# A change to a kernel

A Trainium2 kernel in raw Bass. Each change is traced through the code before it is run; then its result is given, and at the end why.

## The inputs

From the reference program:

~~~python
kernel_name = 'mk_pixart_seq_d2_seqx_r8_2d73e1'
~~~

The reference program's inputs, by name, type and shape:

~~~text
x: float32 [2, 512, 128]
cond_1024: float32 [2, 128]
ctx_1024: float32 [2, 77, 128]
L0_xcond_W_mod: float32 [128, 768]
L0_xcond_b_mod: float32 [768]
L0_xcond_W_qkv: float32 [128, 384]
L0_xcond_b_qkv: float32 [384]
L0_xcond_W_proj: float32 [128, 128]
L0_xcond_b_proj: float32 [128]
L0_xcond_W_qc: float32 [128, 128]
L0_xcond_b_qc: float32 [128]
L0_xcond_W_kvc: float32 [128, 256]
L0_xcond_b_kvc: float32 [256]
L0_xcond_W_cproj: float32 [128, 128]
L0_xcond_b_cproj: float32 [128]
L0_xcond_W_mlp1: float32 [128, 512]
L0_xcond_b_mlp1: float32 [512]
L0_xcond_W_mlp2: float32 [512, 128]
L0_xcond_b_mlp2: float32 [128]
L1_xcond_w_ada: float32 [128, 1152]
L1_xcond_b_ada: float32 [1152]
L1_xcond_w_qkv: float32 [128, 384]
L1_xcond_b_qkv: float32 [384]
L1_xcond_w_so: float32 [128, 128]
L1_xcond_b_so: float32 [128]
L1_xcond_w_q: float32 [128, 128]
L1_xcond_b_q: float32 [128]
L1_xcond_w_kv: float32 [128, 256]
L1_xcond_b_kv: float32 [256]
L1_xcond_w_co: float32 [128, 128]
L1_xcond_b_co: float32 [128]
L1_xcond_w_m1: float32 [128, 1024]
L1_xcond_b_m1: float32 [1024]
L1_xcond_w_m2: float32 [512, 128]
L1_xcond_b_m2: float32 [128]
~~~

## The kernel

This version passes the check below. Parts that the changes do not touch are left out, as marked.

~~~python
from contextlib import ExitStack
import numpy as np
import concourse.bass as bass
from concourse import mybir
ALU = mybir.AluOpType
ACT = mybir.ActivationFunctionType
F32 = mybir.dt.float32
BF16 = mybir.dt.bfloat16
AX_X = mybir.AxisListType.X
B, N, C, S = 2, 512, 128, 77
H, D = 16, 8
P = 128
NT = N // P
SHIFT, WIN = 32, 64
SCALE = float(np.float32(1.0) / np.sqrt(np.float32(D)))
EPS = 1e-6
BIG = 3.0e38
ROWS = 9 * D
G = 4
NG = H // G
HH = 8
HEADS = B * H
UNITS = B * NG * NT
LOOK = G + 3
STEPS = HEADS + LOOK + 2
T_OUT = UNITS // B + LOOK + 2
WINDOWS = "S0 S1 V0 S2 V1 T0 S3 V2 T1 S4 V3 T2 S5 V4 T3 oT S6 V5 T4 out S7 T5 lnT qc".split()
WINDOWS_LATE = {0: ("V6",), 1: ("V7", "T6"), 2: ("T7",)}
NQ, HALF = 4, 256
ARRIVE = ({"oT": -1, "out": 1, "lnT": 3, "qc": 5}, {"oT": 2, "out": 3, "lnT": 4, "qc": 5})
HALVES = B * NT * 2
QUAD = 32
SLOTS, DV = 16, D + 1
# ... lines 34 to 50 left out
OUTS = [("wproj", 1, 1, (0, 2)), ("wcproj", 1, 3, None), ("wmlp2", NC_, 4, (0, 5)),
        ("wso", 1, 6, (1, 2)), ("wco", 1, 8, (1, 5)), ("wm2", NC_, 9, (1, 8))]
GATES = [(0, 2), (0, 5), (1, 2), (1, 5), (1, 8)]
def rooms_in_turns():
    ring = {"M": ["M0", "M1"], "X": ["X0", "X1"], "W": ["W0", "W1"], "Y": ["X0", "X1", "M1"]}
    count, used, turn = {kind: 0 for kind in ring}, {}, {}
    def use(kind, *key):
        if kind in ring:
            room = ring[kind][count[kind] % len(ring[kind])]
            count[kind] += 1
        else:
            room = kind
        turn[key] = (room, used.get(room, 0))
        used[room] = used.get(room, 0) + 1
# ... lines 65 to 68 left out
    for layer in range(2):
# ... lines 70 to 79 left out
        else:
            for b in range(B):
                if b:
                    use("M", "lnT", 3, 1)
                for c in range(NQ):
# ... lines 85 to 90 left out
                use("M1", "mT", 1, b)
        if layer == 0:
# ... lines 93 to 96 left out
            for t in range(STEPS):
                j = t - LOOK - 1
                for q in range(NT):
                    if t < HEADS:
                        use("Y", "max", t, q)
                    if q < 2 and 0 <= t - LOOK < UNITS:
                        use("W", "sT", 0, t - LOOK, q)
                    if q == 1 and t % G == 0 and 1 <= t // G <= B * NG:
                        use("Y", "mT", 0, t // G - 1)
                    if q == 2 and j % NT == 0 and 0 <= j < UNITS:
                        use("M0", "pv", 0, j // NT)
                if t == 1:
# ... lines 109 to 117 stand in the diff
        else:
            def window(item):
                u = int(item[1]) if item[1:].isdigit() else None
                if u is None:
                    use("X", *{"oT": ("oT", 2, 0), "out": ("out", 3, 0), "lnT": ("lnT", 4, 0), "qc": ("qc", 1, 0)}[item])
                elif item[0] == "S":
                    for half in range(2):
                        use("W", "sT", 1, u, half)
                else:
                    use(*(("M0", "pv") if item[0] == "V" else ("M1", "pvT")), 1, u)
            for item in WINDOWS:
                window(item)
        for e in range(-1, HALVES + 3):
# ... lines 131 to 133 left out
                for item in WINDOWS_LATE.get(e, ()):
                    window(item)
            if 1 <= e <= HALVES:
                for part in range(2):
                    use("X", "pT", layer, e - 1, part)
            if e % 2 == 0 and 1 <= e // 2 <= B * NT:
# ... lines 140 to 146 stand in the diff
                                  (11, "M1", ("oT", 2 * layer + 1, 0)), (13, "M1", ("out", 3 * layer + 1, 0)),
                                  (15, "M1", ("lnT", 3 * layer + 2, 0))):
                if e == at:
                    use(room, *key)
            if e > HALVES:
                for c in (0, 1) if e == HALVES + 1 else (2, 3):
# ... lines 153 to 155 left out
        use("M", "oT", 2 * layer + 1, 1)
# ... lines 157 to 168 left out
def build(nc, ins, out):
    with ExitStack() as ctx:
# ... lines 171 to 174 left out
        def each(name, n=B):
            return [sem(f"{name}{i}") for i in range(n)]
        bank = {"X0": 0, "X1": 1, "W0": 2, "W1": 4, "M0": 6, "M1": 7}
# ... lines 178 to 180 left out
        def room(*key):
# ... lines 182 to 185 left out
        def open_room(pe, *key):
# ... lines 187 to 189 left out
            return room(*key)
        def filled(ins_, *key):
            ins_.then_inc(full[TURN[key][0]], 1)
        def read_room(eng, *key):
            r, t = TURN[key]
            eng.wait_ge(full[r], t + 1)
            return room(*key)
        def freed(ins_, *key):
            ins_.then_inc(free[TURN[key][0]], 1)
        def wait_full(eng, *key):
            r, t = TURN[key]
            eng.wait_ge(full[r], t + 1)
        def wait_read(eng, *key):
            r, t = TURN[key]
            eng.wait_ge(free[r], t + 1)
# ... lines 205 to 210 left out
        W = {}
# ... lines 212 to 215 left out
        for name, width in (("wqkv0", 3 * C), ("wproj", C), ("wqc0", C), ("wkv0", 2 * C),
# ... lines 217 to 223 left out
        wqkF = left[:, :, :].rearrange("p k n -> p (k n)")[:, 0:2 * NQ * P]            .rearrange("p (n c j e) -> p n c j e", n=2, c=NQ, j=NQ)
        vecsF = pr[0:NV, 0, 0:NQ * P].rearrange("r (c j e) -> r c j e", c=NQ, j=NQ)
        colsF = sb("colsF", [P, NQ, NV])
# ... lines 227 to 257 left out
        hT = sb("hT", [P, B, N])
        qf = sb("qf", [P, B, N])
        kf = xhat[:, :, :, :].rearrange("p b i c -> p b (i c)")
        res = sb("res", [P, B, 2, N])
        qp = sb("qp", [P, B, 3, N], BF16)
        kp = sb("kp", [P, B, 3, N], BF16)
        oraw = qp[:, :, :, :].rearrange("p b j t -> p (b j t)").bitcast(F32)[:, 0:2 * N]\
            .rearrange("p (k t) -> p k t", k=2)
        QS = [sb(f"QS{b}", [P, H, N], BF16) for b in range(B)]
        KS = [sb(f"KS{b}", [P, H, N], BF16) for b in range(B)]
        QF, KF = [KS[n][:, :, :].rearrange("p h t -> p (h t)").bitcast(F32)
                  .rearrange("p (b c t) -> p b c t", b=B, c=NQ) for n in range(2)]
        V = sb("V", [P, B, NT, H, DV])
        old = QS[1][:, :, :].rearrange("p h t -> p (h t)").bitcast(F32)
        VW = old[:, 0:B * NT * H * 2 * DV].rearrange("p (b i h w e) -> p b i h w e", b=B, i=NT, h=H, w=2)
# ... lines 273 to 278 stand in the diff
        mres = sb("mres", [G * NT, P])
        mparts = sb("mparts", [G * NT, 2, 3, P], BF16)
        big = sb("big", [P, 2, NT * N])
        pT = big
        pcT = [big[0:S, :, :].rearrange("p k (h t) -> p k h t", h=H),
               QS[0][0:S, :, :].rearrange("p h t -> p (h t)").bitcast(F32).rearrange("p (k h t) -> p k h t", k=2, h=H)]
        gT = big[:, :, :].rearrange("p b (c t) -> p b c t", c=NC_)
        rden = sb("rden", [P, 2, SLOTS])
        rdenw = sb("rdenw", [WIN, 2, H, 2])
        o = res[:, :, 0, :].rearrange("p b (i c) -> p b i c", c=C)
        oT = res[:, :, 1, :]
# ... lines 290 to 295 left out
        scr_q = nc.dram_tensor("scr_q", [B, 3 * D, H * N], BF16, kind="Internal").ap()
        scr_k = nc.dram_tensor("scr_k", [B, 5, D, H * N], BF16, kind="Internal").ap()
        s_x = each("x_loaded")
# ... lines 299 to 301 left out
        s_w = {n: sem(f"loaded_{n}") for n in W}
# ... lines 303 to 309 left out
        s_gw = each("gated_weights", len(OUTS))
# ... lines 311 to 315 left out
        s_stat = each("ln_stats")
        s_mv = each("ln_mean_var")
        s_ve = each("ln_var_eps")
        s_rstd = each("ln_rstd")
        s_hat = each("ln_normed")
        s_qsplit = each("q_split_steps")
        s_kres = each("k_rest_ready")
        s_kmid = each("k_second_part_ready")
        s_parts = each("parts_ready")
        s_scr = each("scratch_written")
        s_stack = [each(f"stack_loaded{b}_", NG) for b in range(B)]
        s_ms = sem("max_split_steps")
        s_mrow = [sem("max_rows_loaded_a"), sem("max_rows_loaded_b")]
        s_rden = sem("denominator_inverted")
        s_xb = each("x_with_bias")
# ... lines 331 to 337 left out
        s_nb = sem("negbig_set")
        s_mh = sem("minus_half_set")
        s_wqk = sem("wqk_ready")
        s_fz = sem("row_group_blanks_set")
        s_vwz = sem("window_v_blanks_set")
        s_blank = sem("blank_v_set")
# ... lines 344 to 349 stand in the diff
        def load_x(eng, b):
            eng.dma_start(x[:, b, 0:NT - 1, :], ins["x"][b, SHIFT:SHIFT + (NT - 1) * P, :]
                          .rearrange("(i p) c -> p i c", p=P)).then_inc(s_x[b], 16)
            eng.dma_start(x[0:P - SHIFT, b, NT - 1, :], ins["x"][b, SHIFT + (NT - 1) * P:N, :]).then_inc(s_x[b], 16)
            eng.dma_start(x[P - SHIFT:P, b, NT - 1, :], ins["x"][b, 0:SHIFT, :]).then_inc(s_x[b], 16)
# ... lines 355 to 360 stand in the diff
            eng.dma_start(dst, src).then_inc(s_w[name], 16)
        def load_vecs(eng, loaded, *names):
            for name in names:
                if name == "cond":
                    src, rows = ins["cond_1024"], B
                else:
                    src = ins[name[:2] + "_xcond" + name[2:]].rearrange("(r c) -> r c", c=C)
                    rows = src.shape[0]
                eng.dma_start(vecs[VECS[name]:VECS[name] + rows, :], src).then_inc(loaded, 16)
        def scratch_out(sp, b):
            sp.wait_ge(s_parts[b], 2)
            sp.dma_start(scr_q[b].rearrange("(j d) (h t) -> (d h) j t", j=3, h=H),
                         qp[:, b, :, :]).then_inc(s_scr[b], 16)
            for first, n in ((0, 3), (3, 2)):
                sp.dma_start(scr_k[b, first:first + n].rearrange("i d (h t) -> (d h) i t", h=H),
                             kp[:, b, 0:n, :]).then_inc(s_scr[b], 16)
        def stack_in(sp, b, g):
            sp.wait_ge(s_scr[b], 48)
            w = G * N
            rows = scr_q[b][:, g * w:(g + 1) * w]
            sp.dma_start(QS[b][0:ROWS, G * g:G * (g + 1), :].rearrange("r h t -> r (h t)"),
                         bass.AP(rows.tensor, rows.offset, [[H * N, 3 * D], [0, 3], [1, w]])
                         ).then_inc(s_stack[b][g], 16)
            rows = scr_k[b].rearrange("p d n -> (p d) n")[0:3 * D, g * w:(g + 1) * w]
            sp.dma_start(KS[b][0:ROWS, G * g:G * (g + 1), :].rearrange("r h t -> r (h t)"),
                         bass.AP(rows.tensor, rows.offset, [[H * N, 3 * D], [D * H * N, 3], [1, w]])
# ... lines 387 to 393 left out
        def window_max_rows(sp, b):
            wait_read(sp, "mT", 1, b)
            for j in range(NQ):
                sp.dma_start(QF[QUAD * j + D:QUAD * j + DV, b, :, :].rearrange("o c (i t) -> o (c i) t", t=P),
                             mneg[H * j:H * (j + 1), b, :]).then_inc(s_mwrow[b], 16)
        def pv_done(eng, k):
            n, kt = divmod(k, NT)
            if kt == NT - 1:
                wait_full(eng, "pv", 0, n)
            else:
                eng.wait_ge(s_pvd, n * (NT - 1) + kt + 1)
        def constant_rows(sp):
            sp.wait_ge(s_const, 5)
            for b in range(B):
                for r in range(3):
                    sp.dma_start(KS[b][ROWS + r:ROWS + r + 1, :, :].rearrange("r h (i t) -> r (h i) t", t=P),
                                 krow[:, r * P:(r + 1) * P].unsqueeze(1).broadcast_to([1, H * NT, P]))\
                        .then_inc(s_konst, 16)
        @block.sync
        def _(sp):
# ... lines 414 to 418 left out
            for name, key in (("wkv0", "W_kvc"), ("wproj", "W_proj"), ("wqc0", "W_qc"), ("wcproj", "W_cproj"),
# ... lines 420 to 425 left out
            for g in range(NG):
                stack_in(sp, 0, g)
            for n, (b, g) in enumerate(groups):
                max_rows(sp, b, G * g, G, n, n % 2, s_mrow[n % 2], 3 * (n + 1))
                if n == 0:
                    scratch_out(sp, 1)
                if n < NG:
                    stack_in(sp, 1, n)
                if n == NG:
# ... lines 435 to 439 left out
            for b in range(B):
# ... lines 441 to 443 left out
                sp.dma_start(out[b, SHIFT + (NT - 1) * P:N, :], x[0:P - SHIFT, b, NT - 1, :]).then_inc(s_out, 16)
# ... lines 445 to 447 left out
        def _(pool):
# ... lines 449 to 454 left out
            pool.affine_select(out=mask16[:, :], in_=mask16[:, :], compare_op=ALU.is_ge, fill=0.0, base=0,
                               pattern=[[-D, H]], channel_multiplier=1).then_inc(s_const, 1)
            pool.wait_ge(s_const, 3)
            pool.affine_select(out=mask16[:, :], in_=mask16[:, :], compare_op=ALU.is_ge, fill=0.0, base=D - 1,
                               pattern=[[D, H]], channel_multiplier=-1).then_inc(s_const, 1)
            pool.memset(krow[:, :], 1.0).then_inc(s_const, 1)
            pool.memset(vecsF[:, :, :, D:DV], 1.0).then_inc(s_fz, 1)
            pool.memset(vecsF[:, :, :, DV:QUAD], 0.0).then_inc(s_fz, 1)
            pool.memset(V[:, :, :, :, D:DV], 1.0).then_inc(s_ones, 1)
            pool.memset(vc[:, :, :, :, D:DV], 1.0).then_inc(s_ones, 1)
# ... lines 465 to 467 left out
            def permute_qk():
                pool.wait_ge(s_w["wqkv0"], 16)
                for n in range(2):
                    pool.tensor_copy(wqk[:, n * C:(n + 1) * C].rearrange("p (d h) -> p d h", h=H),
                                     W["wqkv0"][:, n * C:(n + 1) * C].rearrange("p (h d) -> p d h", d=D))\
                        .then_inc(s_wqk, 1)
            def spread_qk():
                pool.wait_ge(s_w["wqkv1"], 16)
                for n in range(2):
                    pool.memset(wqkF[:, n, :, :, D:QUAD], 0.0).then_inc(s_wqk, 1)
                    pool.tensor_copy(wqkF[:, n, :, :, 0:D], W["wqkv1"][:, n * C:(n + 1) * C]
                                     .rearrange("p (c j d) -> p c j d", c=NQ, j=NQ)).then_inc(s_wqk, 1)
            def window_v_blanks():
                pool.wait_ge(s_blank, 3)
                pool.tensor_copy(VW.rearrange("p b i h w e -> p (b i h) (w e)"),
                                 blank[:, :].unsqueeze(1).broadcast_to([P, B * NT * H, 2 * DV])).then_inc(s_vwz, 1)
            def split_k(b):
                wait_read(pool, "qkv", 0, b, "k")
                pool.tensor_tensor(res[:, b, 1, :], kf[:, b, :], kp[:, b, 0, :], ALU.subtract).then_inc(s_kres[b], 1)
                pool.wait_ge(s_kmid[b], 1)
                pool.tensor_tensor(kp[:, b, 2, :], res[:, b, 1, :], kp[:, b, 1, :], ALU.subtract)\
# ... lines 489 to 495 stand in the diff
                            wait_read(pool, "gates", gk // 4)
                            if b == 0:
                                pool.wait_ge(s_gw[n], chunks + 1)
                            for c in range(chunks):
                                pool.tensor_tensor(gw[n, b][:, c * C:(c + 1) * C], W[name][:, c * C:(c + 1) * C],
                                                   gates[:, gk, :], ALU.mult).then_inc(s_gw[n], 1)
                            wait_read(pool, "wide", row // 4)
                            pool.tensor_tensor(gb[:, n, b, :], wide[:, row, :], gates[:, gk, :], ALU.mult)\
# ... lines 504 to 509 left out
            def add_bias(n, b):
                pool.wait_ge(s_gw[n], gw_done(n))
                pool.wait_ge(s_hat[b], n + 1)
                pool.tensor_tensor(x[:, b, :, :], x[:, b, :, :],
                                   gb[:, n, b, :].unsqueeze(1).broadcast_to([P, NT, C]), ALU.add)\
                    .then_inc(s_xb[b], 1)
            def ctx_blocks(layer):
# ... lines 517 to 520 left out
                for b in range(B):
                    pool.tensor_tensor(kblk[:, b, :, :], kcT[:, layer, b, :].unsqueeze(1).broadcast_to([P, H, S]),
                                       mask16[:, :].unsqueeze(2).broadcast_to([P, H, S]), ALU.mult)\
# ... lines 524 to 537 left out
            for n in (1, 2):
                for b in range(B):
                    ln_rstd(n, b)
                    add_bias(n, b)
                    if n == 1 and b == 0:
                        wait_full(pool, "pv", 0, B * NG - 1)
# ... lines 544 to 551 left out
            for e in range(HALVES):
# ... lines 553 to 557 left out
                pool.tensor_tensor(diff[:, k, :].rearrange("p (h s) -> p h s", s=S),
                                   sc[:, k, :].rearrange("p (h s) -> p h s", s=S),
                                   top[:, k, :, 0:1].broadcast_to([P, HH, S]), ALU.subtract).then_inc(s_diff, 1)
                pool.wait_ge(s_ex, HALVES + 2 * (e + 1))
                pool.tensor_tensor(pr[:, k, :], pr[:, k, :], taken[:, k, :], ALU.mult).then_inc(s_pr, 1)
                if e == ARRIVE[1]["out"]:
                    ln_rstd(4, 1)
                if e == ARRIVE[1]["out"] + 2:
# ... lines 566 to 572 left out
        def _(act):
# ... lines 574 to 576 left out
            def ln_out(n, b):
                ps = read_room(act, "lnT", n, b)
# ... lines 579 to 587 left out
                freed(ins_, "lnT", n, b)
            def k_out(b):
                ps = read_room(act, "qkv", 0, b, "k")
                c = VECS["L0_b_qkv"] + 1
                act.activation(kf[:, b, :], ps, ACT.Identity, bias=cols_dh[:, c:c + 1])
                freed(act.activation(kp[:, b, 0, :], ps, ACT.Identity, bias=cols_dh[:, c:c + 1]), "qkv", 0, b, "k")
# ... lines 594 to 596 left out
            def window_k_out(b):
                r = VECS["L1_b_qkv"] + 1
                for c in range(NQ):
                    ps = read_room(act, "qkv", 1, b, "k", c)
                    freed(act.activation(KF[:, b, c, :], ps, ACT.Identity, bias=colsF[:, c, r:r + 1]),
                          "qkv", 1, b, "k", c)
            def exp_sT(u):
                if u >= 2:
                    pv_done(act, u - 2)
                for half in range(2):
                    ps = read_room(act, "sT", 0, u, half)
                    freed(act.activation(pT[:, u % 2, 1024 * half:1024 * (half + 1)], ps, ACT.Exp),
                          "sT", 0, u, half)
            def exp_window(u):
                if u >= 2:
                    wait_full(act, "pv", 1, u - 2)
                for half in range(2):
                    ps = row_groups(read_room(act, "sT", 1, u, half))
                    freed(act.activation(pT[:, u % 2, N * half:N * (half + 1)].rearrange("p (j n) -> p j n", j=2),
                                         ps, ACT.Exp), "sT", 1, u, half)
            def pv_out(kind, layer, n):
                ps = read_room(act, kind, layer, n)
                if n >= 2:
                    wait_full(act, kind + "T", layer, n - 2)
                wide_ = HALF if (kind, layer) == ("pv", 1) else N
                freed(act.activation(oraw[:, n % 2, 0:wide_], ps[:, 0:wide_], ACT.Copy), kind, layer, n)
            def oT_out(m, b):
                ps = read_room(act, "oT", m, b)
                ins_ = act.activation(oT[:, b, :], ps, ACT.Copy)
                freed(ins_, "oT", m, b)
            for layer in range(2):
# ... lines 628 to 637 left out
                if layer == 0:
                    for n in range(3):
                        ps = read_room(act, "wide", n)
                        k = min(4, len(WIDE) - 4 * n)
                        freed(act.activation(wide[:, 4 * n:4 * n + k, :],
                                             ps[:, 0:k * C].rearrange("p (k c) -> p k c", c=C), ACT.Copy), "wide", n)
                    ps = read_room(act, "ctxT")
                    freed(act.activation(ctxT[:, :, :], ps[:, 0:2 * B * S].rearrange("p (l n) -> p l n", l=2), ACT.Copy),
                          "ctxT")
                    for l2 in range(2):
                        ps = read_room(act, "kc", l2)
                        c = VECS["L0_b_kvc" if l2 == 0 else "L1_b_kv"]
                        freed(act.activation(kcT[:, l2, :, :], ps[:, 0:B * S].rearrange("p (b s) -> p b s", b=B),
                                             ACT.Identity, bias=cols[:, c:c + 1]), "kc", l2)
                    for n in range(3):
                        ps = read_room(act, "gates", n)
                        k = min(4, len(GATES) * B - 4 * n)
                        freed(act.activation(gates[:, 4 * n:4 * n + k, :],
                                             ps[:, 0:k * C].rearrange("p (k c) -> p k c", c=C), ACT.Copy), "gates", n)
# ... lines 657 to 672 stand in the diff
                        if u:
                            pv_out("pv", 1, u - 1)
                    oT_out(2, 0)
                    exp_window(6)
                    pv_out("pv", 1, 5)
                    exp_window(7)
                    ln_out(4, 0)
                for e in range(HALVES + 4):
# ... lines 681 to 686 left out
                    if layer == 1 and e < HALVES:
                        ps = read_room(act, "sc", 1, e)
# ... lines 689 to 691 left out
                        freed(act.activation(sc[:, k, :].rearrange("p (a n) -> p a n", a=2),
                                             ps.rearrange("p (a n) -> p a n", a=2)[:, :, 0:HH * S // 2], ACT.Copy),
                              "sc", 1, e)
                        if e == 0:
                            pv_out("pv", 1, 6)
                        if e == 1:
                            pv_out("pv", 1, 7)
# ... lines 699 to 710 left out
                    if 0 <= f < HALVES:
# ... lines 712 to 714 left out
                        for part in range(2):
                            ps = read_room(act, "pT", layer, f, part)
                            h0 = HH * (f % 2) + 4 * part
                            freed(act.activation(pcT[layer][:, s % 2, h0:h0 + 4, :],
                                                 ps[0:S, :].rearrange("p (h t) -> p h t", t=P), ACT.Copy),
                                  "pT", layer, f, part)
# ... lines 721 to 728 stand in the diff
                        oT_out(2 * layer + 1, 0)
                    if e == 16:
                        ln_out(3 * layer + 2, 0)
                for b in range(B):
                    if b:
                        oT_out(2 * layer + 1, 1)
                        ln_out(3 * layer + 2, 1)
                    for c in range(NC_):
                        ps = read_room(act, "mlp", layer, b, c)
# ... lines 738 to 745 left out
                        freed(ins_, "mlp", layer, b, c)
        @block.vector
        def _(dve):
            state = {"rden": 0, "ms": 0}
# ... lines 750 to 764 left out
            def ln_norm(n, b):
                dve.wait_ge(s_rstd[b], n + 1)
                for i in range(NT):
                    last = dve.tensor_scalar(xhat[:, b, i, :], x[:, b, i, :], mv[:, b, i, 0:1], rstd[:, b, i:i + 1],
                                             ALU.subtract, ALU.mult)
                last.then_inc(s_hat[b], 1)
            def q_out(b):
                c = VECS["L0_b_qkv"]
                ps = read_room(dve, "qkv", 0, b, "q")
                dve.tensor_scalar(qf[:, b, :], ps, cols_dh[:, c:c + 1], SCALE, ALU.add, ALU.mult)
                freed(dve.tensor_scalar(qp[:, b, 0, :], ps, cols_dh[:, c:c + 1], SCALE, ALU.add, ALU.mult),
# ... lines 776 to 783 left out
            def window_q_out(b):
                r = VECS["L1_b_qkv"]
                for c in range(NQ):
                    ps = read_room(dve, "qkv", 1, b, "q", c)
                    freed(dve.tensor_scalar(QF[:, b, c, :], ps, colsF[:, c, r:r + 1], SCALE, ALU.add, ALU.mult),
                          "qkv", 1, b, "q", c)
            def window_v_out(b):
                ps = read_room(dve, "qkv", 1, b, "v")
                if b == 0:
                    dve.wait_ge(s_vwz, 1)
                for w in range(2):
                    own = slice(w * WIN, (w + 1) * WIN)
                    ins_ = dve.tensor_tensor(VW[own, b, :, :, w, 0:D],
                                             ps[own, :].rearrange("p (i h d) -> p i h d", i=NT, d=D),
                                             wide[own, BV[1], :].rearrange("p (h d) -> p h d", d=D).unsqueeze(1)
                                             .broadcast_to([WIN, NT, H, D]), ALU.add)
                freed(ins_, "qkv", 1, b, "v")
            def v_out(b):
                layer = 0
                ps = read_room(dve, "qkv", layer, b, "v")
# ... lines 804 to 806 left out
                for i in range(NT):
                    ins_ = dve.tensor_tensor(V[:, b, i, :, 0:D],
                                             ps[:, i * C:(i + 1) * C].rearrange("p (h d) -> p h d", h=H),
                                             wide[:, BV[layer], :].rearrange("p (h d) -> p h d", d=D), ALU.add)
                freed(ins_, "qkv", layer, b, "v")
            def split_max(n, rows, key):
                k = state["ms"]
                slot = n % 2
                ps = read_room(dve, *key)[0:rows, 0:P]
                if n >= 2:
                    dve.wait_ge(s_mrow[slot], 48 * (n // 2))
                dve.tensor_scalar(mparts[0:rows, slot, 0, :], ps, -1.0, None, ALU.mult).then_inc(s_ms, 1)
                dve.wait_ge(s_ms, k + 1)
                ins_ = dve.scalar_tensor_tensor(out=mres[0:rows, :], in0=ps, scalar=-1.0,
                                                in1=mparts[0:rows, slot, 0, :], op0=ALU.mult, op1=ALU.subtract)
                freed(ins_, *key)
# ... lines 823 to 827 left out
                state["ms"] = k + 3
            def divide(key, dst, ni, nh):
                ps = read_room(dve, *key).rearrange("p (i h e) -> p i h e", i=ni, e=QUAD)
                k = state["rden"]
                r = rden[:, k % 2, :].rearrange("p (i h) -> p i h", i=ni)
                dve.reciprocal(r, ps[:, :, :, D]).then_inc(s_rden, 1)
                state["rden"] = k + 1
# ... lines 835 to 840 stand in the diff
                ps = read_room(dve, "out", n, b)
                dve.wait_ge(s_xb[b], n + 1)
                ins_ = dve.tensor_tensor(x[:, b, :, :], ps.rearrange("p (i c) -> p i c", c=C), x[:, b, :, :], ALU.add)
                freed(ins_, "out", n, b)
            def mod_out(layer):
                ps = read_room(dve, "mods", layer)
                c = VECS["L0_b_mod" if layer == 0 else "L1_b_ada"]
                k = MODS[layer]
                freed(dve.tensor_tensor(mod[layer][:, :, :], ps[:, 0:B * k].rearrange("p (k b) -> p k b", b=B),
                                        cols[:, c:c + k].unsqueeze(2).broadcast_to([P, k, B]), ALU.add),
# ... lines 851 to 860 left out
            for w in range(2):
                dve.memset(blank[w * WIN:(w + 1) * WIN, DV * w + D:DV * (w + 1)], 1.0).then_inc(s_blank, 1)
# ... lines 863 to 872 left out
            dve.tensor_copy(vecs_dh[:, :].rearrange("r (d h) -> r d h", h=H),
                            vecs[:, :].rearrange("r (h d) -> r d h", d=D)).then_inc(s_dh, 1)
            dve.tensor_copy(vecsF[:, :, :, 0:D],
                            vecs[:, :].rearrange("r (c j d) -> r c j d", c=NQ, j=NQ)).then_inc(s_dh, 1)
            for b in range(B):
                ln_norm(0, b)
            ps = read_room(dve, "vecs")
            dve.tensor_copy(cols[:, :], ps[:, 0:NV])
            dve.tensor_copy(cols_dh[:, :], ps[:, 64:64 + NV])
            freed(dve.tensor_copy(colsF[:, :, :], ps[:, 128:128 + 64 * NQ].rearrange("p (c r) -> p c r", c=NQ)[:, :, 0:NV]),
                  "vecs")
            dve.wait_ge(s_ht, 1)
            dve.scalar_tensor_tensor(out=silu2[:, :], in0=half_tanh[:, :], scalar=1.0, in1=cols[:, VECS["cond"]:NV],
                                     op0=ALU.add, op1=ALU.mult).then_inc(s_sil, 1)
            dve.wait_ge(s_sil, 1)
            dve.tensor_scalar(silu_c[:, :], silu2[:, :], 0.5, None, ALU.mult).then_inc(s_sil, 1)
            mod_out(0)
            def qc_out(layer, b):
                c = VECS["L0_b_qc" if layer == 0 else "L1_b_q"]
                ps = read_room(dve, "qc", layer, b)
                freed(dve.tensor_scalar(qf[:, b, :], ps, cols[:, c:c + 1], SCALE, ALU.add, ALU.mult), "qc", layer, b)
            def reduce_windows(b):
                for i in range(NT):
                    for half in range(2):
                        ps = row_groups(read_room(dve, "maxw", b, i, half))
                        freed(dve.tensor_reduce(mxw[:, b, 2 * half:2 * half + 2, :, i],
                                                ps.rearrange("p j (c k) -> p j c k", k=WIN), AX_X, ALU.max),
                              "maxw", b, i, half)
                ps = read_room(dve, "mT", 1, b)
                freed(dve.tensor_scalar(mneg[:, b, :], ps[0:H * NT, 0:P], -1.0, None, ALU.mult), "mT", 1, b)
            def divide_window(u):
                b, i = steps[u]
                ps = read_room(dve, "pvT", 1, u)[0:WIN, :].rearrange("p (h q) -> p h q", q=QUAD)[:, :, 0:2 * DV]\
                    .rearrange("p h (w e) -> p h w e", e=DV)
                r = rdenw[:, u % 2, :, :]
                dve.reciprocal(r, ps[:, :, :, D]).then_inc(s_rdenw, 1)
                dve.wait_ge(s_rdenw, u + 1)
                freed(dve.tensor_tensor(ow[b][:, i, :, :].rearrange("p w (h d) -> p h w d", d=D), ps[:, :, :, 0:D],
                                        r.unsqueeze(3).broadcast_to([WIN, H, 2, D]), ALU.mult), "pvT", 1, u)
            def gate_mul(b, c):
                v = VECS["L1_b_m1"] + NC_ + c
                ps = read_room(dve, "mlpb", b, c)
                wait_read(dve, "mlp", 1, b, c)
                freed(dve.scalar_tensor_tensor(out=gT[:, b, c, :], in0=ps[:, 0:N], scalar=cols[:, v:v + 1],
                                               in1=sa[b][c % 2], op0=ALU.add, op1=ALU.mult), "mlpb", b, c)
            for layer in range(2):
# ... lines 919 to 929 left out
                else:
# ... lines 931 to 933 left out
                    for c in range(B):
                        dve.tensor_scalar(chat[:, c, :], ctxt[:, c, :], cmv[:, c, 0:1], crstd[:, c:c + 1],
                                          ALU.subtract, ALU.mult).then_inc(s_chat, 1)
                if layer == 0:
                    for b in range(B):
                        v_out(b)
                    for l2 in range(2):
                        ps = read_room(dve, "vc", l2)
                        for b in range(B):
                            ins_ = dve.tensor_tensor(vc[:, l2, b, :, 0:D],
                                                     ps[0:S, b * C:(b + 1) * C].rearrange("p (h d) -> p h d", d=D),
                                                     wide[0:S, BVC[l2], :].rearrange("p (h d) -> p h d", d=D), ALU.add)
                        freed(ins_, "vc", l2)
                if layer == 0:
                    for t in range(STEPS):
                        n, hh = divmod(t, G)
                        if t < HEADS and hh == 0 and n >= 3:
                            wait_full(dve, "mT", 0, n - 3)
                        for q in range(NT):
                            if t < HEADS:
                                ps = read_room(dve, "max", t, q)
                                freed(dve.tensor_reduce(mx[:, n % 3, NT * hh + q:NT * hh + q + 1], ps, AX_X, ALU.max),
                                      "max", t, q)
                            if q == 1 and hh == 0 and 1 <= n <= B * NG:
                                split_max(n - 1, G * NT, ("mT", 0, n - 1))
                        if t == 1:
# ... lines 960 to 967 stand in the diff
                        if t == T_OUT + 3:
                            ln_norm(1, 0)
                        if t == T_OUT + 7:
                            qc_out(0, 0)
                else:
                    for u in range(NT):
# ... lines 974 to 980 left out
                for e in range(HALVES + 4):
                    k = e % 2
                    if layer == 0 and e < HALVES:
                        ps = read_room(dve, "sc", 0, e)
# ... lines 985 to 991 left out
                        freed(dve.tensor_tensor(
                            sc[:, k, :].rearrange("p (a h s) -> p a h s", a=2, s=S), pv3,
                            cmax[:, k, :].rearrange("p (a h) -> p a h", a=2).unsqueeze(3)
                            .broadcast_to([P, 2, HH // 2, S]), ALU.subtract), "sc", 0, e)
# ... lines 996 to 1016 left out
                    if e >= 5 and e % 2:
                        s = (e - 5) // 2
                        b, i = steps[s]
                        divide(("pvcT", layer, s), o_view(b, i, 1, 0, H), 1, H)
                    if layer == 1 and e in (1, 2):
                        divide_window(5 + e)
                    if e == ARRIVE[layer]["out"]:
                        residual(3 * layer, 1)
                        ln_stats(3 * layer + 1, 1)
                    if e == ARRIVE[layer]["out"] + 1:
                        ln_norm(3 * layer + 1, 1)
                    if e == ARRIVE[layer]["qc"]:
# ... lines 1029 to 1049 left out
        def _(pe):
# ... lines 1051 to 1056 left out
            def qk(b):
                if b == 0:
                    pe.wait_ge(s_w["wqkv0"], 16)
# ... lines 1060 to 1065 left out
            def window_qk(b):
# ... lines 1067 to 1069 left out
                for c in range(NQ):
# ... lines 1071 to 1081 left out
            def o_turn(m, b, *last_pv):
                ps = open_room(pe, "oT", m, b)
                wait_read(pe, *last_pv)
                if m == 2:
                    for i in range(NT):
                        for w in range(2):
                            t0 = i * P + w * WIN
                            last = pe.transpose(ps[:, t0:t0 + WIN], ow[b][:, i, w, :], ident[0:WIN, 0:WIN])
                else:
                    for i in range(NT):
                        last = pe.transpose(ps[:, i * P:(i + 1) * P], o[:, b, i, :], ident[:, :])
# ... lines 1093 to 1099 stand in the diff
                for i in range(NT):
                    last = pe.matmul(ps[:, i * C:(i + 1) * C], oT[:, b, i * P:(i + 1) * P], gw[n, b][:, :],
                                     start=True, stop=True)
                filled(last, "out", n, b)
            def mlp_out(n, b):
                ps = open_room(pe, "out", n, b)
# ... lines 1106 to 1119 left out
            for c in range(NQ):
# ... lines 1121 to 1123 left out
            def wide_rows(n):
                ps = open_room(pe, "wide", n)
                for k in range(4 * n, min(4 * n + 4, len(WIDE))):
                    r = WIDE_ROW[k]
                    last = pe.matmul(ps[:, (k % 4) * C:(k % 4 + 1) * C],
                                     ident[0:NV, r:r + 1].broadcast_to([NV, P]), vecs[:, :],
                                     start=True, stop=True)
                filled(last, "wide", n)
            def mod_columns(layer):
                ps = open_room(pe, "mods", layer)
                pe.wait_ge(s_w[f"wmod{layer}"], 16)
# ... lines 1135 to 1138 left out
            def gate_rows(n):
                ps = open_room(pe, "gates", n)
                for k in range(4 * n, min(4 * n + 4, len(GATES) * B)):
                    (gl, gi), b = GATES[k // B], k % B
                    pe.wait_ge(s_mod, gl + 1)
                    last = pe.matmul(ps[:, (k % 4) * C:(k % 4 + 1) * C],
                                     mod[gl][:, gi, b:b + 1].broadcast_to([P, P]), ident[:, :], start=True, stop=True)
# ... lines 1146 to 1150 left out
            def max_L0(j, q):
                b, h = divmod(j, H)
                if q == 0 and h % G == 0:
                    pe.wait_ge(s_stack[b][h // G], 32)
# ... lines 1155 to 1157 left out
            def sT_L0(j, half):
                n, kt = divmod(j, NT)
                b, g = groups[n]
# ... lines 1161 to 1164 left out
                for t in range(2):
                    h = G * g + 2 * half + t
                    last = pe.matmul(ps[:, t * N:(t + 1) * N], KS[b][0:ROWS + 3, h, kt * P:(kt + 1) * P],
                                     QS[b][0:ROWS + 3, h, :], start=True, stop=True)
                filled(last, "sT", 0, j, half)
            def pv_L0(j):
                n, kt = divmod(j, NT)
                b, g = groups[n]
                ps = open_room(pe, "pv", 0, n) if kt == 0 else room("pv", 0, n)
# ... lines 1174 to 1177 left out
                for hh in range(G):
                    last = pe.matmul(ps[QUAD * hh:QUAD * hh + DV, :], V[:, b, kt, G * g + hh, :],
                                     pT[:, j % 2, hh * N:(hh + 1) * N], start=(kt == 0), stop=(kt == NT - 1))
                if kt == NT - 1:
                    filled(last, "pv", 0, n)
                else:
                    last.then_inc(s_pvd, 1)
            def pv_turn(kind, layer, n):
                ps = open_room(pe, kind + "T", layer, n)
                wait_read(pe, kind, layer, n)
                for i in range(NT):
                    if (kind, layer) == ("pv", 1):
                        last = pe.transpose(ps[0:WIN, i * P:(i + 1) * P], oraw[:, n % 2, i * WIN:(i + 1) * WIN], ident[:, :])
                    else:
                        last = pe.transpose(ps[:, i * P:(i + 1) * P], oraw[:, n % 2, i * P:(i + 1) * P], ident[:, :])
                filled(last, kind + "T", layer, n)
# ... lines 1194 to 1246 left out
            def window(item):
# ... lines 1248 to 1257 left out
                if stage == "S":
                    if i == 0:
                        pe.wait_ge(s_mwrow[b], 16 * NQ)
                    for half in range(2):
                        ps = row_groups(open_room(pe, "sT", 1, u, half))
                        for c in range(NQ):
                            for j in range(2):
                                for w in range(2):
                                    t0, q0 = i * P + w * WIN, QUAD * (2 * half + j)
# ... lines 1267 to 1270 left out
                elif stage == "V":
                    ps = open_room(pe, "pv", 1, u)
# ... lines 1273 to 1276 left out
                    for h in range(H):
                        c, j = divmod(h, NQ)
                        p0 = HALF * j + WIN * c
                        last = pe.matmul(ps[QUAD * j:QUAD * j + 2 * DV, c * WIN:(c + 1) * WIN],
                                         VW[:, b, i, h, :, :].rearrange("p w e -> p (w e)"),
                                         pT[:, u % 2, p0:p0 + WIN], start=True, stop=True)
                    filled(last, "pv", 1, u)
                else:
                    pv_turn("pv", 1, u)
            def qc(layer, b):
                ps = open_room(pe, "qc", layer, b)
                pe.wait_ge(s_w[f"wqc{layer}"], 16)
                wait_read(pe, "lnT", 3 * layer + 1, b)
                filled(pe.matmul(ps, W[f"wqc{layer}"][:, :], hT[:, b, :], start=True, stop=True), "qc", layer, b)
            def mlp_in(layer, b, c):
                name = "wmlp1" if layer == 0 else "wm1"
                w = W[name]
                pe.wait_ge(s_w[name], 16)
# ... lines 1295 to 1302 left out
            for layer in range(2):
# ... lines 1304 to 1315 left out
                if layer == 0:
# ... lines 1317 to 1321 left out
                    for l2, src in enumerate((chat, ctxt)):
                        for b in range(B):
                            last = pe.transpose(ps[:, (l2 * B + b) * S:(l2 * B + b + 1) * S], src[:, b, :], ident[0:S, 0:S])
                    filled(last, "ctxT")
                    wait_read(pe, "ctxT")
                    for l2 in range(2):
                        w = W[f"wkv{l2}"]
                        ps = open_room(pe, "kc", l2)
                        pe.wait_ge(s_w[f"wkv{l2}"], 16)
# ... lines 1331 to 1336 left out
                    for t in range(STEPS):
                        j = t - LOOK - 1
                        for q in range(NT):
                            if t < HEADS:
                                max_L0(t, q)
                            if q < 2 and 0 <= t - LOOK < UNITS:
                                sT_L0(t - LOOK, q)
                            if q == 1 and t % G == 0 and 1 <= t // G <= B * NG:
                                n = t // G - 1
                                mx_turn(("mT", 0, n), mx[:, n % 3, :], G * NT, "max", t - 1, NT - 1)
                            if q == 2 and 0 <= j < UNITS:
                                pv_L0(j)
                        if t == 1:
# ... lines 1350 to 1359 stand in the diff
                            ln_T(1, 0)
                        if t == T_OUT + 7:
                            qc(0, 0)
                else:
                    for item in WINDOWS:
                        window(item)
                for e in range(-1, HALVES + 3):
                    if e + 1 < HALVES:
                        cross_scores(layer, e + 1)
                    if layer == 1:
                        for item in WINDOWS_LATE.get(e, ()):
                            window(item)
                    if 1 <= e <= HALVES:
                        cross_turn(layer, e - 1)
                    if e % 2 == 0 and 1 <= e // 2 <= B * NT:
# ... lines 1375 to 1382 stand in the diff
                        ln_T(3 * layer + 1, 1)
                    if e == ARRIVE[layer]["qc"]:
                        qc(layer, 1)
                    if e == 11:
                        o_turn(2 * layer + 1, 0, "pvcT", layer, NT - 1)
                    if e == 13:
# ... lines 1389 to 1394 left out
                o_turn(2 * layer + 1, 1, "pvcT", layer, B * NT - 1)
# ... lines 1396 to 1410 left out
def kernel(**inputs):
# ... lines 1412 to 1421 left out
    out = nc.dram_tensor("out_0_dram", (B, N, C), _mybir.dt.float32, kind="ExternalOutput").ap()
# ... lines 1423 to 1425 left out
~~~

## The check

Each version is built for the chip and then run in the instruction-level simulator with its race detector on. The run must end, and the outputs must be finite and agree with the reference within bounds. A version can fail by a data race, a semaphore race, a deadlock, NaN or inf, wrong values, a read of memory that it has not written, or a refusal by the build. The simulator fills memory that was never written with NaN and refuses most reads of bytes that still belong to an earlier tile.

## Change 1, to the kernel above

~~~diff
--- before.py
+++ after.py
@@ -109,9 +109,7 @@
                     use("M0", "mods", 1)
                 elif t < 4:
                     use("M0", "gates", max(t - 1, 0))
-                if j > 0 and j % NT == 0:
-                    use("Y", "pvT", 0, j // NT - 1)
-                for at, key in ((T_OUT, ("oT", 0, 0)), (T_OUT + 2, ("out", 0, 0)),
+                for at, key in ((T_OUT + 2, ("out", 0, 0)),
                                 (T_OUT + 5, ("lnT", 1, 0)), (T_OUT + 7, ("qc", 0, 0))):
                     if t == at:
                         use("Y", *key)
@@ -140,7 +138,9 @@
                 use("M0", "pvc", layer, e // 2 - 1)
             if e % 2 == 0 and e >= 4:
                 use("M1", "pvcT", layer, e // 2 - 2)
-            for at, room, key in ((ARRIVE[layer]["oT"], "M1", ("oT", 2 * layer, 1)),
+            if layer == 1 and e == ARRIVE[1]["oT"]:
+                use("M1", "oT", 2, 1)
+            for at, room, key in (
                                   (ARRIVE[layer]["out"], "M1", ("out", 3 * layer, 1)),
                                   (ARRIVE[layer]["lnT"], "W" if layer else "M1", ("lnT", 3 * layer + 1, 1)),
                                   (ARRIVE[layer]["qc"], "W" if layer else "M1", ("qc", layer, 1)),
@@ -273,6 +273,7 @@
         ow = [part.rearrange("p (i w c) -> p i w c", i=NT, w=2)
               for part in (old[0:WIN, 3 * N * 2:3 * N * 2 + 2 * N],
                            kp[:, :, :, :].rearrange("p b j t -> p (b j t)").bitcast(F32)[0:WIN, 0:2 * N])]
+        turned = oraw
         mneg = sb("mneg", [H * NT, B, P])
         mx = sb("mx", [P, 3, G * NT])
         mxw = sb("mxw", [P, B, NQ, NQ, NT])
@@ -344,6 +345,8 @@
         s_mwrow = each("window_max_rows_loaded")
         s_rdenw = sem("window_denominator_inverted")
         s_out = sem("out_stored")
+        s_on = each("self_out_normed")
+        s_oTs = each("self_out_in_channels")
         block = ctx.enter_context(nc.Block())
         groups = [(b, g) for b in range(B) for g in range(NG)]
         steps = [(b, i) for b in range(B) for i in range(NT)]
@@ -355,6 +358,11 @@
         def load_w(eng, name, key):
             src = ins[key]
             dst = W[name][:, :]
+            if name == "wproj":
+                for j in range(NQ):
+                    eng.dma_start(dst[QUAD * j:QUAD * (j + 1), :],
+                                  src.rearrange("(c j d) n -> j c d n", c=NQ, j=NQ)[j]).then_inc(s_w[name], 16)
+                return
             if src.shape[0] != P:
                 src = src.rearrange("(c p) n -> p c n", p=P)
                 dst = dst.rearrange("p (c n) -> p c n", n=C)
@@ -489,7 +497,7 @@
                     .then_inc(s_parts[b], 1)
             def gate_outputs():
                 for n, (name, chunks, row, gate) in enumerate(OUTS):
-                    pool.wait_ge(s_w[name], 16)
+                    pool.wait_ge(s_w[name], 16 * (NQ if name == "wproj" else 1))
                     for b in reversed(range(B)):
                         if gate:
                             gk = GATES.index(gate) * B + b
@@ -657,16 +665,8 @@
                 if layer == 0:
                     for j in range(UNITS):
                         exp_sT(j)
-                        if j and j % NT == 0:
-                            if j == NT:
-                                for b in range(B):
-                                    act.wait_ge(s_scr[b], 48)
-                            pv_out("pv", 0, j // NT - 1)
-                        if j == T_OUT - LOOK:
-                            oT_out(0, 0)
                         if j == T_OUT + 5 - LOOK:
                             ln_out(1, 0)
-                    pv_out("pv", 0, B * NG - 1)
                 else:
                     for u in range(NT + 2):
                         exp_window(u)
@@ -721,8 +721,8 @@
                     f = e - 3 - layer
                     if f >= 0 and f % 2 == 0 and f // 2 < B * NT:
                         pv_out("pvc", layer, f // 2)
-                    if e == ARRIVE[layer]["oT"] + 1:
-                        oT_out(2 * layer, 1)
+                    if layer == 1 and e == ARRIVE[layer]["oT"] + 1:
+                        oT_out(2, 1)
                     if e == ARRIVE[layer]["lnT"] + 1:
                         ln_out(3 * layer + 1, 1)
                     if e == 12:
@@ -835,6 +835,23 @@
                 dve.wait_ge(s_rden, k + 1)
                 freed(dve.tensor_tensor(dst, ps[:, :, :, 0:D], r.unsqueeze(3).broadcast_to([P, ni, nh, D]), ALU.mult),
                       *key)
+            def self_out(n):
+                b, g = groups[n]
+                ps = read_room(dve, "pv", 0, n)
+                freed(dve.transpose(turned[:, n % 2, :], ps), "pv", 0, n)
+                wait_read(dve, "pv", 0, n)
+                tv = turned[:, n % 2, :].rearrange("p (k e) -> p k e", e=QUAD)
+                k = state["rden"]
+                dve.reciprocal(rden[:, k % 2, :], tv[:, :, D]).then_inc(s_rden, 1)
+                state["rden"] = k + 1
+                dve.wait_ge(s_rden, k + 1)
+                dve.tensor_tensor(o[:, b, :, :].rearrange("p i n -> p (i n)").rearrange("p (k e) -> p k e", e=QUAD)
+                                  [:, :, D * g:D * (g + 1)], tv[:, :, 0:D],
+                                  rden[:, k % 2, :].unsqueeze(2).broadcast_to([P, N // QUAD, D]), ALU.mult)\
+                    .then_inc(s_on[b], 1)
+                if g == NG - 1:
+                    dve.wait_ge(s_on[b], NG)
+                    dve.transpose(oT[:, b, :], o[:, b, :, :].rearrange("p i n -> p (i n)")).then_inc(s_oTs[b], 1)
             def o_view(b, i0, ni, h0, nh):
                 return o[:, b, i0:i0 + ni, D * h0:D * (h0 + nh)].rearrange("p i (h d) -> p i h d", d=D)
             def residual(n, b):
@@ -960,8 +977,10 @@
                             mod_out(1)
                         j = t - LOOK - 1
                         if j > 0 and j % NT == 0:
-                            b, g = groups[j // NT - 1]
-                            divide(("pvT", 0, j // NT - 1), o_view(b, 0, NT, G * g, G), NT, G)
+                            if j == NT:
+                                for b in range(B):
+                                    dve.wait_ge(s_scr[b], 48)
+                            self_out(j // NT - 1)
                         if t == T_OUT + 2:
                             residual(0, 0)
                             ln_stats(1, 0)
@@ -1093,7 +1112,10 @@
                 filled(last, "oT", m, b)
             def project(n, m, b):
                 ps = open_room(pe, "out", n, b)
-                wait_read(pe, "oT", m, b)
+                if n == 0:
+                    pe.wait_ge(s_oTs[b], 1)
+                else:
+                    wait_read(pe, "oT", m, b)
                 pe.wait_ge(s_gw[n], B * ((1 if OUTS[n][3] else 0) + 1))
                 if not OUTS[n][3]:
                     pe.wait_ge(s_w[OUTS[n][0]], 16)
@@ -1350,10 +1372,6 @@
                             mod_columns(1)
                         elif t < 4:
                             gate_rows(max(t - 1, 0))
-                        if j > 0 and j % NT == 0:
-                            pv_turn("pv", 0, j // NT - 1)
-                        if t == T_OUT:
-                            o_turn(0, 0, "pvT", 0, NG - 1)
                         if t == T_OUT + 2:
                             project(0, 0, 0)
                         if t == T_OUT + 5:
@@ -1375,8 +1393,8 @@
                         cross_pv(layer, e // 2 - 1)
                     if e % 2 == 0 and e >= 4:
                         pv_turn("pvc", layer, e // 2 - 2)
-                    if e == ARRIVE[layer]["oT"]:
-                        o_turn(2 * layer, 1, "pvT", layer, B * (NG if layer == 0 else NT) - 1)
+                    if layer == 1 and e == ARRIVE[layer]["oT"]:
+                        o_turn(2, 1, "pvT", 1, B * NT - 1)
                     if e == ARRIVE[layer]["out"]:
                         project(3 * layer, 2 * layer, 1)
                     if e == ARRIVE[layer]["lnT"]:
~~~

### Trace

1. Hunks in order.
 - Turn table, self loop: drops `use("Y","pvT",0,...)` and `("oT",0,0)`; ring X0/X1/M1.
 - Turn table, cross loop: `("oT",2*layer,1)` on M1 is kept for layer 1 only.
 - `turned = oraw`: a view of qp, [P,2,512] fp32.
 - New semaphores `s_on[b]`, `s_oTs[b]`.
 - `load_w`: wproj is loaded by four DMAs with permuted rows, 16 each on `s_w["wproj"]`.
 - `gate_outputs`: the wproj wait becomes 64.
 - ACT: `pv_out("pv",0,*)`, `oT_out(0,0)` and the s_scr waits are removed.
 - ACT cross loop: `oT_out(2,1)` for layer 1 only.
 - DVE: new `self_out(n)`, reading PSUM room M0, writing turned, rden, o and oT.
 - DVE self loop: `self_out` replaces `divide`, with the s_scr waits at j == NT.
 - PE `project`: for n == 0 it waits on `s_oTs[b]`.
 - PE: the self `pv_turn` and `o_turn(0,...)` are removed.

2. Constants. HEADS = 2·16 = 32, NT = 4, NG = 4, UNITS = 32, LOOK = 7, STEPS = 41, T_OUT = 25. In the self loop j = t − 8.

3. Turn table against PE. Both sides drop pvT at the same place, after the q loop, and oT at t = 25. In the table `out` is at t = 27, and so is `project(0,0,0)`. In the cross loop `("oT",2,1)` comes after pvcT and before out on both sides. The turn numbers therefore agree with the order of PE.

4. Layout: does the permuted weight match? `pv_L0` writes head hh of group g to partitions 32hh..32hh+8, tokens along the free dimension. The Trainium skill's VectorE page says that a DVE transpose works in independent 32×32 blocks. So turned[32hh+r, 32k+e] = ps[32hh+e, 32k+r], with token 32k+r and dimension e; column e = 8 is the denominator.
 The product goes to o[32hh+r, 32k+8g+d]. The second transpose gives oT[32hh+8g+d, 32k+r]. The original channel is 32g+8hh+d, that is (c j d) with c = g, j = hh. The load puts src (c, j, d) on partition 32j+8c+d. These are the same, so the contraction is right. `gates` rows come from a broadcast over all partitions, so the row permutation leaves the gating alone.

5. wproj DMA. Each destination is [32,128], each source [4,8,128]: equal counts, partitions in dim 0 only. `stack_in` already pairs a [72,w] destination with a [24,3,w] source. Total 4·16 = 64 = 16·NQ. In `project` the plain wait `s_w[...] >= 16` is only for ungated entries, and wproj has gate (0,2). Closed.

6. Unwritten rows of M0. The transpose reads all 128 partitions, though pv writes 9 in each quadrant. The removed Copy read the same `ps[:, 0:512]`. Only columns e ≤ 8 of `turned` are read afterwards, so other rows do not reach o.

7. Overlay of turned on qp. At j == NT the DVE waits s_scr[0] and s_scr[1] ≥ 48, which are three full DMAs each. `scratch_out` itself waits s_parts ≥ 2, so the splits that use `res` have ended. SP reaches `scratch_out(sp,1)` after `max_rows` for n = 0, whose split the DVE does at t = 4, before t = 12. These new waits close no cycle.

8. Same-engine read after write in `self_out`. Transpose to reciprocal: `wait_read(dve,"pv",0,n)`. Reciprocal to multiply: `wait_ge(s_rden, k+1)`. Four multiplies to the final transpose: `wait_ge(s_on[b], NG)`. The warning that DRAIN does not order such reads is met.

9. oraw later. ACT writes slot 0 again at pvc n = 0. PE's opening of M0 for it follows pv 7's turn, freed by the transpose of `self_out(7)`, behind the DVE multiply of n = 6; the VectorE queue is strict FIFO. Slot 1 at pvc n = 1 follows cross-score work that the DVE issues after `self_out(7)`. No suspicion remains that comes before the next point.

10. Who frees room M0, and when? Before the change ACT freed it: after `exp_sT(4)` it ran `pv_out("pv",0,0)`, on a queue that does not wait for the max matmuls of the same step. Now the only release of `("pv",0,n)` is `freed(dve.transpose(turned[:, n % 2, :], ps), "pv", 0, n)`.
 In the DVE program that call stands after `for q in range(NT)`, at `if j > 0 and j % NT == 0`. For n = 0 it is at t = 12, j = 4, after the reads of max(12,0), max(12,1), max(12,2), max(12,3).

11. Where does PE need the release? The table has `if q == 2 and j % NT == 0 ...: use("M0","pv",0,j//NT)`, so pv 0 is opened at t = 8 and pv 1 at t = 12, both in M0, a single bank (6). PE's step at t = 12 runs:
 - q = 0: max(12,0), sT(5,0).
 - q = 1: max(12,1), sT(5,1), mT for n = 2.
 - q = 2: max(12,2), then `pv_L0(4)`: kt = 0, n = 1, so `open_room(pe,"pv",0,1)`.
 - q = 3: max(12,3), after it in program order.
 The use of M0 just before pv 1 is pv 0; mods and gates were at t < 4. So opening pv 1 must await free[M0] from pv 0. The body of `open_room` is left out, but the turn counts with `free[...]` have no other purpose in opening a room.

12. Does that close a cycle? At t = 12 < HEADS the DVE executes `ps = read_room(dve, "max", t, q)` for q = 3, which waits for full of max(12,3). PE has not issued max(12,3): it stands behind `pv_L0(4)`. PE waits there for the transpose in `self_out(0)`. The DVE issues this transpose only after max(12,3).
 - PE: pv_L0(4) waits for free[M0] ← DVE self_out(0).
 - DVE: max(12,3) waits for full ← PE, after pv_L0(4).
 Both streams are in program order and semaphore waits are not passed. PE's reorder window pulls only LDWEIGHTS ahead, and matmuls stay in order by the TensorE page.

13. Can anything else break it? No other engine frees pv 0, as the ACT call was removed. A surplus of free[M0] is excluded, one release per turn. Step 12 does not depend on timing: by t = 12 the mT split at q = 1 has all it needs, and the streams still stop at q = 2 and q = 3. The same clash would recur at t = 16, 20, 24 and 28.

14. Weighing. Layout, weight load, overlay and the DVE's own dependencies close. The release of M0 moved from ACT to a place in the DVE stream that needs a PE matmul issued later than the one awaiting the release. This is met on every schedule at the second group of the self attention, before any output. The forecast is a deadlock between PE and DVE.

Verdict before the run: it deadlocks (chance of passing: 4 in 100).

### Result

The version deadlocked.

~~~text
DeadlockException: Deadlock detected!
simulate(): machine quiescent with 6 timeline(s) still parked — deadlock:
  Core 0: PE waits for ACT, ACT waits for PE.
  Core 0: PE is stuck at I-3390 (EventSemaphore, just before kernel.py:1201): free_M0 (Sem110) is 10 and must be >= 11. ACT I-674 (Activation, kernel.py:630) would add 1, but comes 91 instructions after I-520, where ACT is stuck; 41 more instructions would add to it.
  Core 0: ACT is stuck at I-520 (EventSemaphore, just before kernel.py:616): pv_done (Sem191) is 3 and must be >= 4. PE I-3394 (Matmult, kernel.py:1201) would add 1, but comes 4 instructions after I-3390, where PE is stuck; 20 more instructions would add to it.
  Core 0: SP is stuck at I-122 (DMACopy, kernel.py:400): max_split_steps (Sem179) is 9 and must be >= 12. DVE I-1455 (TensorScalarPtr, kernel.py:818) would add 1, but comes 21 instructions after I-1415, where DVE is stuck; 14 more instructions would add to it.
  Core 0: PL is stuck at I-251 (EventSemaphore, just before kernel.py:508): loaded_wso (Sem127) is 0 and must be >= 16. SP I-132 (DMACopy, kernel.py:369) would add 16, but comes 8 instructions after I-122, where SP is stuck.
  Core 0: DVE is stuck at I-1415 (TensorReduce, kernel.py:972): full_X0 (Sem100) is 19 and must be >= 20. PE I-3396 (Matmult, kernel.py:1178) would add 1, but comes 5 instructions after I-3390, where PE is stuck; 74 more instructions would add to it.
~~~

## Trying a fix

Step 12 of the trace found this cycle: at t = 12 PE stands before kernel.py:1201 needing free_M0 11 while it is 10, and DVE awaits full_X0 20 from a matmul 5 instructions further on. ACT's pv_done, SP and PL stall behind them.

~~~diff
--- before.py
+++ after.py
@@ -965,4 +965,10 @@
                     for t in range(STEPS):
                         n, hh = divmod(t, G)
+                        j = t - LOOK - 1
+                        if j > 0 and j % NT == 0:
+                            if j == NT:
+                                for b in range(B):
+                                    dve.wait_ge(s_scr[b], 48)
+                            self_out(j // NT - 1)
                         if t < HEADS and hh == 0 and n >= 3:
                             wait_full(dve, "mT", 0, n - 3)
@@ -976,10 +982,4 @@
                         if t == 1:
                             mod_out(1)
-                        j = t - LOOK - 1
-                        if j > 0 and j % NT == 0:
-                            if j == NT:
-                                for b in range(B):
-                                    dve.wait_ge(s_scr[b], 48)
-                            self_out(j // NT - 1)
                         if t == T_OUT + 2:
                             residual(0, 0)
~~~

PE fills pv 0 at t = 11, q = 2, and DVE now frees it before any max of t = 12; the same holds at t = 16 to 40. The s_scr waits need only the split of t = 4 and earlier work. Turn counts and rden order stay the same. What remains is risk in code that has not yet run: the oraw overlay's reuse, the values of both block transposes, and left-out waits. These look sound in the printed lines. Chance of passing: 82 in 100.

The patched version passed the check.

The pass confirms the cure: every M0 release by `self_out` now precedes the max reads of its step. It adds no wait, but those reads now stand behind `self_out`. A call after the q = 2 read and before q = 3 would also break the cycle. What the forecast says of the `s_scr` waits rests partly on left-out lines. The patched version was not run on a chip.

## Why change 1 failed

The code decides the rule: a release must not stand behind work that its waiter issues only after being released. Before the change ACT freed the room, and its stream read none of the max results. The message's summary pairs PE with ACT, but ACT is a secondary victim: the release owed is DVE's. A chip would hang too (not run); the Trainium skill's page on debugging hangs lists unsatisfiable semaphore waits.

The trace in hindsight. The verdict before the run was right. Steps 10 to 12 decided it, and they hold. Recount of step 12: with 48 max turns and 2 mT turns in Y before t = 12, max(12,3) has ring index 54, and 54 mod 3 = 0 gives X0, the room named for DVE. This assumes that the left-out lines take no turn in Y before the loop. Step 13's repeats at t = 16 to 28 hold by the code, but were not reached. Step 11 rested on the left-out body of `open_room`; the stuck wait on M0's release confirms it. The layout, weight load and overlay of steps 4 to 9 are untouched by the repair, so the patched version's pass supports them for the simulator only. Step 9 leans on left-out lines.

To carry over. When the release of a room moves to another engine, place that engine's release against the step where the waiting engine reopens the room, and check that no earlier wait in the releasing stream needs, directly or through another engine, work that the waiting engine issues after the reopening.
